# A change to a kernel

A Trainium2 kernel in Tile for eight cores. Each change is traced through the code before it is run; then its result is given, and at the end why.

## The inputs

From the reference program:

~~~python
kernel_name = 'mk_prb_d1_jaxref_r8_989fe9'
_drawn_inputs = setup_float32
def setup_float32(seed: int=0):
    np.random.seed(seed)
    _w = jnp.asarray
    def _L0_attn_setup():
        import jax, jax.numpy as jnp
        import numpy as np
        H = 16
        TOPK_RATIO = 0.05
        LN_EPS = 1e-05
        def _layernorm(t, gamma, beta):
            mu = t.mean(-1, keepdims=True)
            var = t.var(-1, keepdims=True)
            return (t - mu) * jax.lax.rsqrt(var + LN_EPS) * gamma + beta
        key = jax.random.key(0)
        ks = jax.random.split(key, 4)
        B, N, C = (2, 256, 128)
        x = jax.random.normal(ks[0], (B, N, C), dtype=jnp.float32)
        Wqkv = jax.random.normal(ks[1], (3 * C, C), dtype=jnp.float32) * (1.0 / np.sqrt(C))
        Wproj = jax.random.normal(ks[2], (C, C), dtype=jnp.float32) * (1.0 / np.sqrt(C))
        return {'x': x, 'Wqkv': Wqkv, 'bqkv': jnp.zeros((3 * C,), jnp.float32), 'q_gamma': jnp.ones((C // H,), jnp.float32), 'q_beta': jnp.zeros((C // H,), jnp.float32), 'k_gamma': jnp.ones((C // H,), jnp.float32), 'k_beta': jnp.zeros((C // H,), jnp.float32), 'alpha': jnp.full((H,), 0.5, jnp.float32), 'Wproj': Wproj, 'bproj': jnp.zeros((C,), jnp.float32)}
    _L0_attn_in = _L0_attn_setup()
    def _L0_ffn_setup():
        import jax, jax.numpy as jnp
        import numpy as np
        NUM_OPS, B, T, D = (8, 8, 64, 128)
        key = jax.random.key(0)
        k1, k2, k3, k4 = jax.random.split(key, 4)
        x = jax.random.normal(k1, (B, T, D), dtype=jnp.float32)
        W = jax.random.normal(k2, (NUM_OPS, D, D), dtype=jnp.float32) * 0.02
        b = jnp.zeros((NUM_OPS, D), dtype=jnp.float32)
        logits = 0.001 * jax.random.normal(k3, (NUM_OPS,), dtype=jnp.float32)
        u = jax.random.uniform(k4, (NUM_OPS,), dtype=jnp.float32, minval=1e-06, maxval=1.0 - 1e-06)
        return {'x': x, 'W': W, 'b': b, 'logits': logits, 'u': u}
    _L0_ffn_in = _L0_ffn_setup()
    _d = {'L0_attn_x': _L0_attn_in['x'], 'L0_attn_Wqkv': _L0_attn_in['Wqkv'], 'L0_attn_bqkv': _L0_attn_in['bqkv'], 'L0_attn_q_gamma': _L0_attn_in['q_gamma'], 'L0_attn_q_beta': _L0_attn_in['q_beta'], 'L0_attn_k_gamma': _L0_attn_in['k_gamma'], 'L0_attn_k_beta': _L0_attn_in['k_beta'], 'L0_attn_alpha': _L0_attn_in['alpha'], 'L0_attn_Wproj': _L0_attn_in['Wproj'], 'L0_attn_bproj': _L0_attn_in['bproj'], 'L0_ffn_W': _L0_ffn_in['W'], 'L0_ffn_b': _L0_ffn_in['b'], 'L0_ffn_logits': _L0_ffn_in['logits'], 'L0_ffn_u': _L0_ffn_in['u']}
    _x0 = _d['L0_attn_x']
    _d['L0_attn_x'] = jax.random.normal(jax.random.fold_in(jax.random.key(0), 1), (32, 256, 128), dtype=_x0.dtype)
    del _x0
    return _d
def setup_float32(seed=0):
    import zlib
    import numpy as np
    out = dict(_drawn_inputs(seed))
    spreads = {'L0_attn_bqkv': (0.0, 0.1),
     'L0_attn_q_gamma': (1.0, 0.2),
     'L0_attn_q_beta': (0.0, 0.1),
     'L0_attn_k_gamma': (1.0, 0.2),
     'L0_attn_k_beta': (0.0, 0.8),
     'L0_attn_alpha': (0.5, 0.6),
     'L0_attn_bproj': (0.0, 0.1),
     'L0_ffn_b': (0.0, 0.1)}
    factors = {}
    for name, (base, spread) in spreads.items():
        noise = np.random.default_rng([zlib.crc32(name.encode()), seed]).standard_normal(out[name].shape)
        drawn = base * np.exp(spread * noise) if base else spread * noise
        out[name] = jnp.asarray(drawn.astype(out[name].dtype))
    for name, factor in factors.items():
        out[name] = (out[name] * factor).astype(out[name].dtype)
    return out
def setup_inputs():
    return {k: jnp.asarray(v).astype(jnp.bfloat16) for k, v in setup_float32(0).items()}
~~~

## The kernel

This version passes the check below.

~~~python
import numpy as np
import ml_dtypes
import concourse.bass as bass
from concourse import mybir
F32, F16, BF16 = mybir.dt.float32, mybir.dt.float16, mybir.dt.bfloat16
ALU = mybir.AluOpType
AF = mybir.ActivationFunctionType
AX = mybir.AxisListType
NB = 4
SCALE = 1.0 / float(np.sqrt(8.0))
EPS = 1e-5
def input_shard_spec():
    return {"L0_attn_x": (("core_a", "core_b", "hbm"), None, None)}
def kernel(tc, ins, outs):
    nc = tc.nc
    V, A, G, T, S = nc.vector, nc.scalar, nc.gpsimd, nc.tensor, nc.sync
    x, out = ins["L0_attn_x"], outs[0]
    blk = (np.arange(128)[:, None] // 8 == np.arange(128)[None, :] // 8).astype(np.float32)
    eye = np.eye(128, dtype=np.float32)
    c16 = nc.inline_tensor(np.concatenate([eye, eye - blk / 8, blk], 1).astype(np.float16), name="c16")
    c32 = nc.inline_tensor((blk / 8).astype(np.float32), name="c32")
    pad = np.zeros((128, 2, 4, 32), np.float32)
    for j in range(4):
        pad[:, 0, j, 8 * j:8 * j + 8] = 1.0
        pad[:, 1, j, 8 * j:8 * j + 8] = 2e-8
    cbf = nc.inline_tensor(pad.reshape(128, 256).astype(ml_dtypes.bfloat16), name="cbf")
    io8 = nc.inline_tensor(np.tile(np.arange(8, dtype=np.float32), (128, 1)), name="io8")
    def dram_ap(t, off, ap):
        base = t[tuple(slice(None) for _ in t.shape)]
        return bass.AP(base.tensor, base.offset + off, ap)
    with (
        tc.sbuf_pool(name="const", bufs=1) as cp,
        tc.sbuf_pool(name="batch", bufs=2) as bp,
        tc.sbuf_pool(name="work", bufs=4) as wp,
        tc.psum_pool(name="ps", bufs=1) as pp,
    ):
        A.preload_act_table_set("natural_log_exp_and_others")
        xts = []
        for b in range(NB):
            xt = cp.tile([128, 2, 128], BF16, name=f"xt{b}")
            xts.append(xt)
        S.dma_start(out=xts[0][:], in_=x[0].rearrange("(p t) c -> p t c", t=2))
        k16 = cp.tile([128, 3, 128], F16, name="k16")
        A.dma_start(out=k16[:], in_=c16[:, :].rearrange("p (a b) -> p a b", a=3))
        ident, cmat, bmask = k16[:, 0, :], k16[:, 1, :], k16[:, 2, :]
        wq = cp.tile([128, 3, 128], BF16, name="wq")
        S.dma_start(out=wq[:], in_=ins["L0_attn_Wqkv"].rearrange("(s o) c -> o s c", s=3))
        bavg = cp.tile([128, 128], F32, name="bavg")
        A.dma_start(out=bavg[:], in_=c32[:, :])
        bqk = cp.tile([128, 2], BF16, name="bqk")
        S.dma_start(out=bqk[:], in_=dram_ap(ins["L0_attn_bqkv"], 0, [[1, 128], [128, 2]]))
        gbb = cp.tile([128, 4], BF16, name="gbb")
        for i, nm in enumerate(("L0_attn_q_gamma", "L0_attn_k_gamma", "L0_attn_q_beta", "L0_attn_k_beta")):
            (S if i % 2 else A).dma_start(out=gbb[:, i:i + 1], in_=dram_ap(ins[nm], 0, [[0, 16], [1, 8], [1, 1]]))
        for b in range(1, NB):
            S.dma_start(out=xts[b][:], in_=x[b].rearrange("(p t) c -> p t c", t=2))
        onesp = cp.tile([128, 2, 4, 32], BF16, name="onesp")
        S.dma_start(out=onesp[:], in_=cbf[:, :].rearrange("p (a j c) -> p a j c", a=2, j=4))
        bv = cp.tile([128, 128], BF16, name="bv")
        S.dma_start(out=bv[:], in_=dram_ap(ins["L0_attn_bqkv"], 256, [[0, 128], [1, 128]]))
        wp_ = cp.tile([128, 128], BF16, name="wp_")
        S.dma_start(out=wp_[:], in_=ins["L0_attn_Wproj"][:, :])
        wb = cp.tile([128, 8, 256], BF16, name="wb")
        S.dma_start(out=wb[:, :, 0:128], in_=ins["L0_ffn_W"].rearrange("n d e -> d n e"))
        A.dma_start(out=wb[:, :, 128:256], in_=dram_ap(ins["L0_ffn_b"], 0, [[0, 128], [128, 8], [1, 128]]))
        bpr = cp.tile([128, 128], BF16, name="bpr")
        S.dma_start(out=bpr[:], in_=dram_ap(ins["L0_attn_bproj"], 0, [[0, 128], [1, 128]]))
        alb = cp.tile([128, 1], BF16, name="alb")
        A.dma_start(out=alb[:], in_=dram_ap(ins["L0_attn_alpha"], 0, [[1, 16], [0, 8], [1, 1]]))
        lu = cp.tile([128, 2, 8], BF16, name="lu")
        S.dma_start(out=lu[:, 0, :], in_=dram_ap(ins["L0_ffn_logits"], 0, [[0, 128], [1, 8]]))
        A.dma_start(out=lu[:, 1, :], in_=dram_ap(ins["L0_ffn_u"], 0, [[0, 128], [1, 8]]))
        iota = cp.tile([128, 8], F32, name="iota")
        A.dma_start(out=iota[:], in_=io8[:, :])
        epst = cp.tile([128, 1], F32, name="epst")
        V.memset(epst[:], EPS)
        gb = cp.tile([128, 4], F32, name="gb")
        V.tensor_copy(gb[:], gbb[:])
        KP = [cp.tile([128, 4, 256], F16, name=f"KP{b}") for b in range(NB)]
        QP = [cp.tile([128, 4, 256], F16, name=f"QP{b}") for b in range(NB)]
        for b in range(NB):
            G.memset(KP[b][:], 1.0)
        QTM = [cp.tile([128, 2, 4, 4, 32], F16, name=f"QTM{b}") for b in range(2)]
        VP = [cp.tile([128, 2, 16, 32], BF16, name=f"VP{b}") for b in range(2)]
        VS = [cp.tile([128, 2, 132], BF16, name=f"VS{b}") for b in range(2)]
        for b in range(2):
            G.memset(QTM[b][:], 0.0)
            G.memset(VP[b][:], 0.0)
            G.memset(VS[b][:], 1.0)
        pw = pp.tile([128, 512], F32, name="ms", tag="ms", bufs=2)
        T.matmul(pw[:, 0:128], lhsT=wq[:, 0, :], rhs=cmat, start=True, stop=True)
        T.matmul(pw[:, 128:256], lhsT=wq[:, 1, :], rhs=cmat, start=True, stop=True)
        T.matmul(pw[:, 256:384], lhsT=wq[:, 2, :], rhs=ident, start=True, stop=True)
        T.matmul(pw[:, 384:386], lhsT=cmat, rhs=bqk[:], start=True, stop=True)
        wqk = cp.tile([128, 256], F16, name="wqk")
        A.copy(out=wqk[:], in_=pw[:, 0:256])
        wv = cp.tile([128, 128], BF16, name="wv")
        A.copy(out=wv[:], in_=pw[:, 256:384])
        bqc = cp.tile([128, 2], F32, name="bqc")
        A.copy(out=bqc[:], in_=pw[:, 384:386])
        late = {}
        def late_consts():
            pw2 = pp.tile([128, 512], F32, name="ms", tag="ms", bufs=2)
            T.matmul(pw2[:, 0:128], lhsT=wp_[:], rhs=ident, start=True, stop=True)
            wpt = cp.tile([128, 128], BF16, name="wpt")
            A.copy(out=wpt[:], in_=pw2[:, 0:128])
            yield
            al = cp.tile([128, 6], F32, name="al")
            A.activation(al[:, 0:1], alb[:], AF.Abs)
            A.activation(al[:, 1:2], al[:, 0:1], AF.Exp, scale=-1.0)
            A.activation(al[:, 2:3], alb[:], AF.Sign)
            yield
            V.tensor_scalar(al[:, 1:2], al[:, 1:2], 1.0, None, op0=ALU.add)
            V.reciprocal(al[:, 3:4], al[:, 1:2])
            V.tensor_scalar(al[:, 3:4], al[:, 3:4], -0.5, None, op0=ALU.add)
            V.tensor_tensor(al[:, 3:4], al[:, 3:4], al[:, 2:3], op=ALU.mult)
            V.tensor_scalar(al[:, 4:5], al[:, 3:4], 0.5, None, op0=ALU.add)
            V.tensor_scalar(al[:, 5:6], al[:, 3:4], -1.0, 0.5, op0=ALU.mult, op1=ALU.add)
            late.update(wpt=wpt, a=al[:, 4:5], na=al[:, 5:6])
            yield
            lm = cp.tile([128, 8], F32, name="lm")
            V.max(out=lm[:], in_=lu[:, 0, :])
            el = cp.tile([128, 8], F32, name="el")
            A.activation(el[:], lu[:, 0, :], AF.Exp, bias=lm[:, 0:1], scale=-1.0)
            lnu = cp.tile([128, 8], F32, name="lnu")
            A.activation(lnu[:], lu[:, 1, :], AF.Ln)
            yield
            sc = cp.tile([128, 8], F32, name="sc")
            V.tensor_tensor(sc[:], el[:], lnu[:], op=ALU.mult)
            sm = cp.tile([128, 8], F32, name="sm")
            V.max(out=sm[:], in_=sc[:])
            si = cp.tile([128, 8], mybir.dt.uint32, name="si")
            V.max_index(out=si[:], in_max=sm[:], in_values=sc[:])
            sif = cp.tile([128, 1], F32, name="sif")
            V.tensor_copy(sif[:], si[:, 0:1])
            oh = cp.tile([128, 8], F32, name="oh")
            V.tensor_scalar(oh[:], iota[:], sif[:], None, op0=ALU.is_equal)
            yield
            wsel = cp.tile([128, 256], F32, name="wsel")
            wtmp = cp.tile([128, 256], F32, name="wtmp")
            G.tensor_scalar(wsel[:], wb[:, 0, :], oh[:, 0:1], 1.0, op0=ALU.mult, op1=ALU.mult)
            for i in range(1, 8):
                yield
                G.tensor_scalar(wtmp[:], wb[:, i, :], oh[:, i:i + 1], 1.0, op0=ALU.mult, op1=ALU.mult)
                G.tensor_tensor(wsel[:], wsel[:], wtmp[:], op=ALU.add)
            wf = cp.tile([128, 128], BF16, name="wf")
            G.tensor_copy(wf[:], wsel[:, 0:128])
            bsum = cp.tile([128, 128], F32, name="bsum")
            G.tensor_tensor(bsum[:], wsel[:, 128:256], bpr[:], op=ALU.add)
            late.update(wf=wf, bsum=bsum)
        st = {}
        every = [cp.tile([128, 8, 256], BF16, name=f"every{b}") for b in range(NB)]
        def prologue(b):
            s = st[b] = {}
            xt = xts[b]
            bs = bp.tile([128, 2, 6], F32, name="bs")
            mv = bp.tile([128, 2, 2], F32, name="mv")
            for t in range(2):
                V.bn_stats(out=bs[:, t, :], in_=xt[:, t, :])
            for t in range(2):
                V.bn_aggr(out=mv[:, t, :], in_=bs[:, t, :])
            yield
            rs = bp.tile([128, 2], F32, name="rs")
            A.activation(rs[:], mv[:, :, 1], AF.Ln, bias=epst[:])
            A.activation(rs[:], rs[:], AF.Exp, scale=-0.5)
            yield
            nm = bp.tile([128, 2], F32, name="nm")
            V.scalar_tensor_tensor(nm[:], mv[:, :, 0], -1.0, rs[:], op0=ALU.mult, op1=ALU.mult)
            xn = bp.tile([128, 2, 128], F16, name="xn")
            for t in range(2):
                V.tensor_scalar(xn[:, t, :], xt[:, t, :], rs[:, t:t + 1], nm[:, t:t + 1], op0=ALU.mult, op1=ALU.add)
            yield
            pt = pp.tile([128, 2, 128], F16, name="pt", tag="ms", bufs=2)
            xnT = s["xnT"] = bp.tile([128, 256], F16, name="xnT", bufs=4)
            for t in range(2):
                T.transpose(pt[:, t, :], xn[:, t, :], ident)
            A.copy(out=xnT[:], in_=pt[:])
            yield
            pq = pp.tile([128, 2, 256], F32, name="pq", tag="ms", bufs=2)
            for i in range(2):
                T.matmul(pq[:, i, :], lhsT=wqk[:, 128 * i:128 * i + 128], rhs=xnT[:], start=True, stop=True)
            sq = bp.tile([128, 2, 256], F32, name="sq")
            for i in range(2):
                A.activation(sq[:, i, :], pq[:, i, :], AF.Square, bias=bqc[:, i:i + 1])
            yield
            pv = pp.tile([128, 2, 256], F32, name="pv", tag="ms", bufs=2)
            T.matmul(pv[:], lhsT=bavg[:], rhs=sq[:], start=True, stop=True)
            rq = bp.tile([128, 2, 256], F32, name="rq")
            A.activation(rq[:], pv[:], AF.Ln, bias=epst[:])
            A.activation(rq[:], rq[:], AF.Exp, scale=-0.5)
            yield
            qn = bp.tile([128, 2, 256], F32, name="qn")
            qk = bp.tile([128, 2, 256], F16, name="qk")
            for i in range(2):
                V.scalar_tensor_tensor(qn[:, i, :], pq[:, i, :], bqc[:, i:i + 1], rq[:, i, :], op0=ALU.add, op1=ALU.mult)
                G.tensor_scalar(qk[:, i, :], qn[:, i, :], gb[:, i:i + 1], gb[:, 2 + i:3 + i], op0=ALU.mult, op1=ALU.add)
            yield
            for j in range(4):
                for g in range(4):
                    for i in range(2):
                        dst = (QP if i == 0 else KP)[b]
                        eng = S if (b or (g + i) % 2 == 0) else A
                        eng.dma_start(out=dst[32 * g:32 * g + 8, j, :], in_=qk[32 * g + 8 * j:32 * g + 8 * j + 8, i, :])
            ptk = pp.tile([128, 2, 2, 128], F16, name="ptk", tag="ms", bufs=2)
            for t in range(2):
                for i in range(2):
                    T.transpose(ptk[:, t, i, :], qk[:, i, 128 * t:128 * t + 128], ident)
            yield
            qtm = QTM[b % 2]
            for t in range(2):
                A.copy(out=qtm[:, t, :, :, 0:8].rearrange("p j g d -> p g j d"),
                       in_=ptk[:, t, 0, :].rearrange("p (g j d) -> p g j d", g=4, j=4))
            mx = bp.tile([128, 64], F32, name="mx")
            tk = ptk[:].rearrange("p t i (h d) -> p (t i h) d", d=8)
            V.tensor_reduce(mx[:], tk, axis=AX.X, op=ALU.max)
            yield
            ls = bp.tile([128, 64, 8], F16, name="ls")
            V.tensor_tensor(ls[:], tk, mx[:].unsqueeze(2).to_broadcast([128, 64, 8]), op=ALU.subtract)
            ex = bp.tile([128, 2, 2, 128], F16, name="ex")
            A.activation(ex[:], ls[:].rearrange("p (t i h) d -> p t i (h d)", t=2, i=2), AF.Exp)
            yield
            sk = bp.tile([128, 2, 16], F32, name="sk")
            V.tensor_reduce(sk[:], ex[:, :, 1, :].rearrange("p t (h d) -> p t h d", d=8), axis=AX.X, op=ALU.add)
            V.reciprocal(sk[:], sk[:])
            pvv = pp.tile([128, 2, 128], F32, name="pvv", tag="ms", bufs=2)
            for t in range(2):
                T.matmul(pvv[:, t, :], lhsT=xnT[:, 128 * t:128 * t + 128], rhs=wv[:], start=True, stop=True)
            yield
            kf = bp.tile([128, 2, 16, 8], F16, name="kf")
            for t in range(2):
                G.tensor_tensor(kf[:, t], ex[:, t, 1, :].rearrange("p (h d) -> p h d", d=8),
                                sk[:, t, :].unsqueeze(2).to_broadcast([128, 16, 8]), op=ALU.mult)
            vs, vp = VS[b % 2], VP[b % 2]
            for t in range(2):
                V.tensor_tensor(vs[:, t, 0:128], pvv[:, t, :], bv[:], op=ALU.add)
            yield
            for t in range(2):
                a = vp[:, t]
                dst = bass.AP(a.tensor, a.offset, [list(a.ap[0]), [128, 4], [40, 4], [1, 8]])
                G.tensor_copy(dst, vs[:, t, 0:128].rearrange("p (g j d) -> p g j d", g=4, j=4))
            pkv = pp.tile([128, 132], F32, name="pkv", tag="ms", bufs=2)
            for t in range(2):
                T.matmul(pkv[:, 0:129], lhsT=kf[:, t].rearrange("p h d -> p (h d)"), rhs=vs[:, t, 0:129], start=(t == 0), stop=(t == 1))
            yield
            kvb = bp.tile([128, 128], BF16, name="kvb")
            V.tensor_tensor(kvb[:], pkv[:, 0:128], bmask, op=ALU.mult)
            ks = bp.tile([128, 1], F32, name="ks")
            V.tensor_scalar(ks[:], pkv[:, 128:129], 1e-6, None, op0=ALU.add)
            ksb = bp.tile([128, 128], F16, name="ksb")
            V.tensor_scalar(ksb[:], bmask, ks[:], None, op0=ALU.mult)
            pe = pp.tile([128, 2, 128], F16, name="pe", tag="ms", bufs=2)
            for t in range(2):
                T.transpose(pe[:, t, :], ex[:, t, 0, :], ident)
            eqT = bp.tile([128, 256], F16, name="eqT")
            A.copy(out=eqT[:], in_=pe[:])
            yield
            pl = pp.tile([128, 2, 256], F32, name="pl", tag="ms", bufs=2)
            T.matmul(pl[:, 0, :], lhsT=kvb[:], rhs=eqT[:], start=True, stop=True)
            T.matmul(pl[:, 1, :], lhsT=ksb[:], rhs=eqT[:], start=True, stop=True)
            rl = bp.tile([128, 256], F32, name="rl")
            A.activation(rl[:], pl[:, 1, :], AF.Ln)
            A.activation(rl[:], rl[:], AF.Exp, scale=-1.0)
            yield
            ol = s["ol"] = bp.tile([128, 256], F32, name="ol", bufs=3)
            V.scalar_tensor_tensor(ol[:], pl[:, 0, :], late["na"], rl[:], op0=ALU.mult, op1=ALU.mult)
        U = {}
        def scores(u, g):
            b, j = divmod(u, 4)
            qp, kp = QP[b], KP[b]
            if g == 0:
                U[u] = dict(m8=wp.tile([128, 2, 4, 16], F32, name="m8"), es=[])
            ps = U[u]["ps", g] = pp.tile([128, 2, 256], F32, name="sc", tag="sc", bufs=2)
            for t in range(2):
                T.matmul(ps[:, t, :], lhsT=qp[32 * g:32 * g + 8, j, 128 * t:128 * t + 128],
                         rhs=kp[32 * g:32 * g + 8, j, :], start=True, stop=True)
        def topk(u, g):
            ps, m8 = U[u].pop(("ps", g)), U[u]["m8"]
            s2 = wp.tile([128, 2, 256], F32, name="s2")
            for t in range(2):
                V.max(out=m8[:, t, g, 0:8], in_=ps[:, t, :])
            for t in range(2):
                V.match_replace(out=s2[:, t, :], in_to_replace=m8[:, t, g, 0:8], in_values=ps[:, t, :], imm_value=-3.0e38)
            for t in range(2):
                V.max(out=m8[:, t, g, 8:16], in_=s2[:, t, :])
        def stats(u):
            b, j = divmod(u, 4)
            m8, qtm = U[u]["m8"], QTM[b % 2]
            v1, v12, v13 = m8[:, :, :, 0], m8[:, :, :, 11], m8[:, :, :, 12]
            q8, q9, q10 = (qtm[:, :, j, :, r] for r in (8, 9, 10))
            mg = wp.tile([128, 2, 4], F32, name="mg")
            A.activation(mg[:], v1, AF.Abs, scale=4e-6)
            G.tensor_scalar(q8, v1, -1.0, 1.0, op0=ALU.mult, op1=ALU.mult)
            w = wp.tile([128, 2, 4], F32, name="w")
            G.tensor_tensor(w[:], v12, v13, op=ALU.add)
            G.tensor_scalar(w[:], w[:], -0.5, 0.0, op0=ALU.mult, op1=ALU.add)
            G.tensor_tensor(w[:], w[:], mg[:], op=ALU.add)
            G.tensor_tensor(w[:], w[:], q8, op=ALU.subtract)
            G.tensor_copy(q9, w[:])
            G.tensor_tensor(q10, w[:], q9, op=ALU.subtract)
        def stats_t(u):
            b, j = divmod(u, 4)
            qtm = QTM[b % 2]
            pqa = pp.tile([128, 2, 128], F16, name="pqa", tag="pqa", bufs=1)
            for t in range(2):
                T.transpose(pqa[:, t, :], qtm[:, t, j].rearrange("p g r -> p (g r)"), ident)
            qa = U[u]["qa"] = wp.tile([128, 256], F16, name="qa", bufs=2)
            A.copy(out=qa[:], in_=pqa[:])
        def weights(u, g, last):
            b, j = divmod(u, 4)
            kp, qa = KP[b], U[u]["qa"]
            pE = pp.tile([128, 2, 256], F32, name="st", tag="st", bufs=2)
            for mh in range(2):
                T.matmul(pE[:, mh, :], lhsT=kp[32 * g:32 * g + 9, j, 128 * mh:128 * mh + 128],
                         rhs=qa[32 * g:32 * g + 9, :], start=True, stop=True)
            e = wp.tile([128, 2, 256], F16, name="e", bufs=12)
            A.activation(e[:], pE[:], AF.Exp, scale=SCALE)
            pT = pp.tile([128, 2, 256], F32, name="st", tag="st", bufs=2)
            for mh in range(2):
                T.matmul(pT[:, mh, :], lhsT=kp[32 * g:32 * g + 11, j, 128 * mh:128 * mh + 128],
                         rhs=qa[32 * g:32 * g + 11, :], start=True, stop=True)
            sg = wp.tile([128, 2, 256], F16, name="sg", bufs=6)
            A.activation(sg[:], pT[:], AF.Sign)
            em = wp.tile([128, 2, 256], F16, name="em", bufs=12)
            (V if last else G).tensor_tensor(em[:], e[:], sg[:], op=ALU.mult)
            U[u]["es"].append((e, em))
        def av_mm(u, mh):
            b, j = divmod(u, 4)
            if j == 0 and mh == 0:
                st[b]["av"] = pp.tile([128, 2, 256], F32, name="av", tag="av", bufs=1)
            av, es = st[b]["av"], U[u]["es"]
            for (which, src, slot) in (("v", 0, 0), ("v", 1, 0), ("o", 0, 1), ("o", 1, 1), ("z", 0, 1)):
                for g in range(4):
                    h = 4 * g + j
                    lhsT = VP[b % 2][:, mh, h, :] if which == "v" else onesp[:, 0 if which == "o" else 1, j, :]
                    first = j == 0 and mh == 0 and which == "v" and src == 0
                    last = j == 3 and mh == 1 and (which, src) in (("v", 1), ("z", 0))
                    T.matmul(av[32 * g:32 * g + 32, slot, :], lhsT=lhsT, rhs=es[g][src][:, mh, :],
                             start=first, stop=last, skip_group_check=True)
        def epilogue(b, cc):
            s = st[b]
            av = s["av"]
            rd = bp.tile([128, 256], F32, name="rd")
            A.activation(rd[:], av[:, 1, :], AF.Ln)
            A.activation(rd[:], rd[:], AF.Exp, scale=-1.0)
            yield
            o1 = bp.tile([128, 256], F32, name="o1")
            V.scalar_tensor_tensor(o1[:], av[:, 0, :], late["a"], rd[:], op0=ALU.mult, op1=ALU.mult)
            oT = bp.tile([128, 256], BF16, name="oT")
            (V if b == NB - 1 else G).tensor_tensor(oT[:], o1[:], s["ol"][:], op=ALU.add)
            yield
            xr = bp.tile([128, 2, 128], F32, name="xr")
            for t in range(2):
                G.tensor_tensor(xr[:, t, :], xts[b][:, t, :], late["bsum"][:], op=ALU.add)
            pf = pp.tile([128, 2, 128], F32, name="pf", tag="ms", bufs=2)
            for t in range(2):
                T.matmul(pf[:, t, :], lhsT=s["xnT"][:, 128 * t:128 * t + 128], rhs=late["wf"][:], start=True, stop=False)
                T.matmul(pf[:, t, :], lhsT=oT[:, 128 * t:128 * t + 128], rhs=late["wpt"][:], start=False, stop=True)
            yield
            fin = bp.tile([128, 2, 128], BF16, name="fin")
            V.tensor_tensor(fin[:], pf[:], xr[:], op=ALU.add)
            yield
            cc.remote_dma_broadcast_einops(every[b][:], fin[:].rearrange("p t c -> p (t c)"), remote_sem=cc.sems[b], repeat="R p f -> S p R f")
            cc.wait_inc(cc.sems[b], 16, acquire=[every[b][:]])
            S.dma_start(out=out.rearrange("(r b) (p t) c -> b p r (t c)", b=NB, t=2)[b], in_=every[b][:])
        NU = 4 * NB
        LB, LV = 6, 12
        with (
            tc.manual_schedule(),
            tc.collective(replica_groups=[list(range(8))], shared_outs=[e[:] for e in every], sems=NB) as cc,
        ):
            pro0 = prologue(0)
            for _ in range(8):
                next(pro0)
            gens = [late_consts(), pro0]
            scores(0, 0)
            for i in range(4 * NU + LV + 2):
                u, g = divmod(i, 4)
                if i + 1 < 4 * NU:
                    scores(*divmod(i + 1, 4))
                if i < 4 * NU:
                    topk(u, g)
                if g == 0 and 1 <= u <= NU:
                    stats(u - 1)
                if g == 1 and 1 <= u <= NU:
                    stats_t(u - 1)
                if 0 <= i - LB < 4 * NU:
                    weights(*divmod(i - LB, 4), last=i >= 4 * NU)
                k = i - LV + 2
                if k >= 0 and k % 4 in (0, 1) and k // 4 < NU:
                    av_mm(k // 4, k % 4)
                    if k % 16 == 13:
                        gens.append(epilogue(k // 16, cc))
                        continue
                if i % 16 == 5 and i // 16 + 1 < NB:
                    gens.append(prologue(i // 16 + 1))
                for gen in list(gens):
                    for _ in range(2 if i < 5 else 1):
                        if next(gen, 1) is not None:
                            gens.remove(gen)
                            break
            for gen in gens:
                for _ in gen:
                    pass
~~~

## The check

Each version is built for the chip and then run in the instruction-level simulator with its race detector on. The run must end, and the outputs must be finite and agree with the reference within bounds. A version can fail by a data race, a semaphore race, a deadlock, NaN or inf, wrong values, a read of memory that it has not written, or a refusal by the build. The simulator fills memory that was never written with NaN and refuses most reads of bytes that still belong to an earlier tile. Tile gives a tile its slot at its first write; tiles of one tag take their slots in the order in which the code first writes them, while other ready work may be reordered; a deadlock over slots is found when the kernel is built.

## Change 1, to the kernel above

~~~diff
--- before.py
+++ after.py
@@ -17,69 +17,76 @@
     x, out = ins["L0_attn_x"], outs[0]
     blk = (np.arange(128)[:, None] // 8 == np.arange(128)[None, :] // 8).astype(np.float32)
     eye = np.eye(128, dtype=np.float32)
+    sel = np.zeros((128, 4, 128), np.float32)
+    for g in range(4):
+        for j in range(4):
+            for d in range(8):
+                sel[32 * g + 8 * j + d, j, 32 * g + d] = 1.0
+    one_rows = np.zeros((128, 1), np.float32)
+    for g in range(4):
+        one_rows[32 * g + 8:32 * g + 11] = 1.0
     c16 = nc.inline_tensor(np.concatenate([eye, eye - blk / 8, blk], 1).astype(np.float16), name="c16")
-    c32 = nc.inline_tensor((blk / 8).astype(np.float32), name="c32")
+    cs16 = nc.inline_tensor(sel.reshape(128, 512).astype(np.float16), name="cs16")
+    c32 = nc.inline_tensor(np.concatenate([blk / 8, one_rows, np.tile(np.arange(8, dtype=np.float32), (128, 1))], 1), name="c32")
     pad = np.zeros((128, 2, 4, 32), np.float32)
     for j in range(4):
         pad[:, 0, j, 8 * j:8 * j + 8] = 1.0
         pad[:, 1, j, 8 * j:8 * j + 8] = 2e-8
     cbf = nc.inline_tensor(pad.reshape(128, 256).astype(ml_dtypes.bfloat16), name="cbf")
-    io8 = nc.inline_tensor(np.tile(np.arange(8, dtype=np.float32), (128, 1)), name="io8")
-    def dram_ap(t, off, ap):
-        base = t[tuple(slice(None) for _ in t.shape)]
-        return bass.AP(base.tensor, base.offset + off, ap)
     with (
         tc.sbuf_pool(name="const", bufs=1) as cp,
         tc.sbuf_pool(name="batch", bufs=2) as bp,
         tc.sbuf_pool(name="work", bufs=4) as wp,
         tc.psum_pool(name="ps", bufs=1) as pp,
     ):
+        xts = [cp.tile([128, 2, 128], BF16, name=f"xt{b}") for b in range(NB)]
+        S.dma_start(out=xts[0][:], in_=x[0].rearrange("(p t) c -> p t c", t=2))
+        wq = cp.tile([128, 3, 128], BF16, name="wq")
+        A.dma_start(out=wq[:], in_=ins["L0_attn_Wqkv"].rearrange("(s o) c -> o s c", s=3))
+        k16 = cp.tile([128, 3, 128], F16, name="k16")
+        S.dma_start(out=k16[:], in_=c16[:, :].rearrange("p (a b) -> p a b", a=3))
+        ident, cmat, bmask = k16[:, 0, :], k16[:, 1, :], k16[:, 2, :]
         A.preload_act_table_set("natural_log_exp_and_others")
-        xts = []
-        for b in range(NB):
-            xt = cp.tile([128, 2, 128], BF16, name=f"xt{b}")
-            xts.append(xt)
-        S.dma_start(out=xts[0][:], in_=x[0].rearrange("(p t) c -> p t c", t=2))
-        k16 = cp.tile([128, 3, 128], F16, name="k16")
-        A.dma_start(out=k16[:], in_=c16[:, :].rearrange("p (a b) -> p a b", a=3))
-        ident, cmat, bmask = k16[:, 0, :], k16[:, 1, :], k16[:, 2, :]
-        wq = cp.tile([128, 3, 128], BF16, name="wq")
-        S.dma_start(out=wq[:], in_=ins["L0_attn_Wqkv"].rearrange("(s o) c -> o s c", s=3))
-        bavg = cp.tile([128, 128], F32, name="bavg")
-        A.dma_start(out=bavg[:], in_=c32[:, :])
-        bqk = cp.tile([128, 2], BF16, name="bqk")
-        S.dma_start(out=bqk[:], in_=dram_ap(ins["L0_attn_bqkv"], 0, [[1, 128], [128, 2]]))
-        gbb = cp.tile([128, 4], BF16, name="gbb")
-        for i, nm in enumerate(("L0_attn_q_gamma", "L0_attn_k_gamma", "L0_attn_q_beta", "L0_attn_k_beta")):
-            (S if i % 2 else A).dma_start(out=gbb[:, i:i + 1], in_=dram_ap(ins[nm], 0, [[0, 16], [1, 8], [1, 1]]))
-        for b in range(1, NB):
-            S.dma_start(out=xts[b][:], in_=x[b].rearrange("(p t) c -> p t c", t=2))
+        rw = cp.tile([1, 640], BF16, name="rw")
+        off, o = {}, 0
+        for nm in ("L0_attn_bqkv", "L0_attn_q_gamma", "L0_attn_k_gamma", "L0_attn_q_beta", "L0_attn_k_beta",
+                   "L0_attn_alpha", "L0_attn_bproj", "L0_ffn_logits", "L0_ffn_u"):
+            n = ins[nm].shape[0]
+            off[nm] = (o, n)
+            o += n
+        def row(nm, lo=0, n=None):
+            a, m = off[nm]
+            return rw[0:1, a + lo:a + lo + (m if n is None else n)]
+        def load_row(eng, nm):
+            eng.dma_start(out=row(nm), in_=ins[nm][:].unsqueeze(0))
+        load_row(S, "L0_attn_bqkv")
+        kc32 = cp.tile([128, 137], F32, name="kc32")
+        A.dma_start(out=kc32[:], in_=c32[:, :])
+        bavg, onerow, iota = kc32[:, 0:128], kc32[:, 128:129], kc32[:, 129:137]
+        for nm in ("L0_attn_k_gamma", "L0_attn_k_beta", "L0_attn_q_gamma", "L0_attn_q_beta"):
+            load_row(S, nm)
+        ksel = cp.tile([128, 4, 128], F16, name="ksel")
+        S.dma_start(out=ksel[:], in_=cs16[:, :].rearrange("p (j c) -> p j c", j=4))
+        S.dma_start(out=xts[1][:], in_=x[1].rearrange("(p t) c -> p t c", t=2))
+        wp_ = cp.tile([128, 128], BF16, name="wp_")
+        S.dma_start(out=wp_[:], in_=ins["L0_attn_Wproj"][:, :])
+        load_row(S, "L0_attn_alpha")
         onesp = cp.tile([128, 2, 4, 32], BF16, name="onesp")
         S.dma_start(out=onesp[:], in_=cbf[:, :].rearrange("p (a j c) -> p a j c", a=2, j=4))
-        bv = cp.tile([128, 128], BF16, name="bv")
-        S.dma_start(out=bv[:], in_=dram_ap(ins["L0_attn_bqkv"], 256, [[0, 128], [1, 128]]))
-        wp_ = cp.tile([128, 128], BF16, name="wp_")
-        S.dma_start(out=wp_[:], in_=ins["L0_attn_Wproj"][:, :])
-        wb = cp.tile([128, 8, 256], BF16, name="wb")
-        S.dma_start(out=wb[:, :, 0:128], in_=ins["L0_ffn_W"].rearrange("n d e -> d n e"))
-        A.dma_start(out=wb[:, :, 128:256], in_=dram_ap(ins["L0_ffn_b"], 0, [[0, 128], [128, 8], [1, 128]]))
-        bpr = cp.tile([128, 128], BF16, name="bpr")
-        S.dma_start(out=bpr[:], in_=dram_ap(ins["L0_attn_bproj"], 0, [[0, 128], [1, 128]]))
-        alb = cp.tile([128, 1], BF16, name="alb")
-        A.dma_start(out=alb[:], in_=dram_ap(ins["L0_attn_alpha"], 0, [[1, 16], [0, 8], [1, 1]]))
-        lu = cp.tile([128, 2, 8], BF16, name="lu")
-        S.dma_start(out=lu[:, 0, :], in_=dram_ap(ins["L0_ffn_logits"], 0, [[0, 128], [1, 8]]))
-        A.dma_start(out=lu[:, 1, :], in_=dram_ap(ins["L0_ffn_u"], 0, [[0, 128], [1, 8]]))
-        iota = cp.tile([128, 8], F32, name="iota")
-        A.dma_start(out=iota[:], in_=io8[:, :])
+        for nm in ("L0_ffn_logits", "L0_ffn_u", "L0_attn_bproj"):
+            load_row(S, nm)
+        wb = cp.tile([128, 8, 128], BF16, name="wb")
+        S.dma_start(out=wb[:], in_=ins["L0_ffn_W"].rearrange("n d e -> d n e"))
+        fb = cp.tile([8, 128], BF16, name="fb")
+        S.dma_start(out=fb[:], in_=ins["L0_ffn_b"][:, :])
+        for b in range(2, NB):
+            S.dma_start(out=xts[b][:], in_=x[b].rearrange("(p t) c -> p t c", t=2))
         epst = cp.tile([128, 1], F32, name="epst")
         V.memset(epst[:], EPS)
-        gb = cp.tile([128, 4], F32, name="gb")
-        V.tensor_copy(gb[:], gbb[:])
+        ones = cp.tile([1, 128], BF16, name="ones")
+        V.memset(ones[:], 1.0)
         KP = [cp.tile([128, 4, 256], F16, name=f"KP{b}") for b in range(NB)]
         QP = [cp.tile([128, 4, 256], F16, name=f"QP{b}") for b in range(NB)]
-        for b in range(NB):
-            G.memset(KP[b][:], 1.0)
         QTM = [cp.tile([128, 2, 4, 4, 32], F16, name=f"QTM{b}") for b in range(2)]
         VP = [cp.tile([128, 2, 16, 32], BF16, name=f"VP{b}") for b in range(2)]
         VS = [cp.tile([128, 2, 132], BF16, name=f"VS{b}") for b in range(2)]
@@ -87,17 +94,29 @@
             G.memset(QTM[b][:], 0.0)
             G.memset(VP[b][:], 0.0)
             G.memset(VS[b][:], 1.0)
-        pw = pp.tile([128, 512], F32, name="ms", tag="ms", bufs=2)
+        pw = pp.tile([128, 512], F32, name="pw", tag="st", bufs=2)
         T.matmul(pw[:, 0:128], lhsT=wq[:, 0, :], rhs=cmat, start=True, stop=True)
         T.matmul(pw[:, 128:256], lhsT=wq[:, 1, :], rhs=cmat, start=True, stop=True)
         T.matmul(pw[:, 256:384], lhsT=wq[:, 2, :], rhs=ident, start=True, stop=True)
-        T.matmul(pw[:, 384:386], lhsT=cmat, rhs=bqk[:], start=True, stop=True)
+        pc = pp.tile([128, 16], F32, name="pc", tag="st", bufs=2)
+        for i in range(2):
+            T.matmul(pc[:, i:i + 1], lhsT=row("L0_attn_bqkv", 128 * i, 128), rhs=ones[0:1, 0:1], start=True, stop=True)
         wqk = cp.tile([128, 256], F16, name="wqk")
         A.copy(out=wqk[:], in_=pw[:, 0:256])
+        bqk = cp.tile([128, 2], BF16, name="bqk")
+        A.copy(out=bqk[:], in_=pc[:, 0:2])
+        T.matmul(pc[:, 8:10], lhsT=cmat, rhs=bqk[:], start=True, stop=True)
+        bqc = cp.tile([128, 2], F32, name="bqc")
         wv = cp.tile([128, 128], BF16, name="wv")
-        A.copy(out=wv[:], in_=pw[:, 256:384])
-        bqc = cp.tile([128, 2], F32, name="bqc")
-        A.copy(out=bqc[:], in_=pw[:, 384:386])
+        gb = cp.tile([128, 4], F32, name="gb")
+        def more_consts():
+            A.copy(out=bqc[:], in_=pc[:, 8:10])
+            rx = cp.tile([1, 4, 16, 8], BF16, name="rx")
+            V.tensor_copy(rx[:], row("L0_attn_q_gamma", 0, 32).rearrange("p (i d) -> p i d", i=4).unsqueeze(2).to_broadcast([1, 4, 16, 8]))
+            for i in range(4):
+                T.matmul(pc[:, 2 + i:3 + i], lhsT=rx[0:1, i].rearrange("p a d -> p (a d)"), rhs=ones[0:1, 0:1], start=True, stop=True)
+            V.tensor_copy(gb[:], pc[:, 2:6])
+            A.copy(out=wv[:], in_=pw[:, 256:384])
         late = {}
         def late_consts():
             pw2 = pp.tile([128, 512], F32, name="ms", tag="ms", bufs=2)
@@ -106,6 +125,16 @@
             A.copy(out=wpt[:], in_=pw2[:, 0:128])
             yield
             al = cp.tile([128, 6], F32, name="al")
+            pa = pp.tile([128, 32], F32, name="pa", tag="ms", bufs=2)
+            ax = cp.tile([1, 16, 8], BF16, name="ax")
+            G.tensor_copy(ax[:], row("L0_attn_alpha").unsqueeze(2).to_broadcast([1, 16, 8]))
+            T.matmul(pa[:, 0:1], lhsT=ax[:].rearrange("p a d -> p (a d)"), rhs=ones[0:1, 0:1], start=True, stop=True)
+            T.matmul(pa[:, 8:16], lhsT=ones[:], rhs=row("L0_ffn_logits"), start=True, stop=True)
+            T.matmul(pa[:, 16:24], lhsT=ones[:], rhs=row("L0_ffn_u"), start=True, stop=True)
+            lu = cp.tile([128, 2, 8], F32, name="lu")
+            A.copy(out=lu[:].rearrange("p a b -> p (a b)"), in_=pa[:, 8:24])
+            alb = cp.tile([128, 1], F32, name="alb")
+            A.copy(out=alb[:], in_=pa[:, 0:1])
             A.activation(al[:, 0:1], alb[:], AF.Abs)
             A.activation(al[:, 1:2], al[:, 0:1], AF.Exp, scale=-1.0)
             A.activation(al[:, 2:3], alb[:], AF.Sign)
@@ -134,20 +163,24 @@
             sif = cp.tile([128, 1], F32, name="sif")
             V.tensor_copy(sif[:], si[:, 0:1])
             oh = cp.tile([128, 8], F32, name="oh")
-            V.tensor_scalar(oh[:], iota[:], sif[:], None, op0=ALU.is_equal)
-            yield
-            wsel = cp.tile([128, 256], F32, name="wsel")
-            wtmp = cp.tile([128, 256], F32, name="wtmp")
+            V.tensor_scalar(oh[:], iota, sif[:], None, op0=ALU.is_equal)
+            oh16 = cp.tile([128, 8], F16, name="oh16")
+            V.tensor_scalar(oh16[:], iota, sif[:], None, op0=ALU.is_equal)
+            yield
+            po = pp.tile([8, 128], F16, name="po", tag="ms", bufs=2)
+            T.transpose(po[:], oh16[:], ident)
+            ohT = cp.tile([8, 128], BF16, name="ohT")
+            A.copy(out=ohT[:], in_=po[:])
+            wsel = cp.tile([128, 128], F32, name="wsel")
+            wtmp = cp.tile([128, 128], F32, name="wtmp")
             G.tensor_scalar(wsel[:], wb[:, 0, :], oh[:, 0:1], 1.0, op0=ALU.mult, op1=ALU.mult)
             for i in range(1, 8):
                 yield
                 G.tensor_scalar(wtmp[:], wb[:, i, :], oh[:, i:i + 1], 1.0, op0=ALU.mult, op1=ALU.mult)
                 G.tensor_tensor(wsel[:], wsel[:], wtmp[:], op=ALU.add)
             wf = cp.tile([128, 128], BF16, name="wf")
-            G.tensor_copy(wf[:], wsel[:, 0:128])
-            bsum = cp.tile([128, 128], F32, name="bsum")
-            G.tensor_tensor(bsum[:], wsel[:, 128:256], bpr[:], op=ALU.add)
-            late.update(wf=wf, bsum=bsum)
+            G.tensor_copy(wf[:], wsel[:])
+            late.update(wf=wf, ohT=ohT)
         st = {}
         every = [cp.tile([128, 8, 256], BF16, name=f"every{b}") for b in range(NB)]
         def prologue(b):
@@ -193,14 +226,18 @@
             qk = bp.tile([128, 2, 256], F16, name="qk")
             for i in range(2):
                 V.scalar_tensor_tensor(qn[:, i, :], pq[:, i, :], bqc[:, i:i + 1], rq[:, i, :], op0=ALU.add, op1=ALU.mult)
-                G.tensor_scalar(qk[:, i, :], qn[:, i, :], gb[:, i:i + 1], gb[:, 2 + i:3 + i], op0=ALU.mult, op1=ALU.add)
-            yield
-            for j in range(4):
-                for g in range(4):
-                    for i in range(2):
-                        dst = (QP if i == 0 else KP)[b]
-                        eng = S if (b or (g + i) % 2 == 0) else A
-                        eng.dma_start(out=dst[32 * g:32 * g + 8, j, :], in_=qk[32 * g + 8 * j:32 * g + 8 * j + 8, i, :])
+                (G if b else V).tensor_scalar(qk[:, i, :], qn[:, i, :], gb[:, i:i + 1], gb[:, 2 + i:3 + i], op0=ALU.mult, op1=ALU.add)
+            yield
+            for i in (1, 0):
+                for jj in range(2):
+                    pz = pp.tile([128, 2, 256], F32, name="pz", tag="ms", bufs=2)
+                    for j2 in range(2):
+                        T.matmul(pz[:, j2, :], lhsT=ksel[:, 2 * jj + j2, :], rhs=qk[:, i, :], start=True, stop=True)
+                    if i:
+                        A.activation(KP[b][:, 2 * jj:2 * jj + 2, :], pz[:], AF.Identity, bias=onerow)
+                    else:
+                        A.copy(out=QP[b][:, 2 * jj:2 * jj + 2, :], in_=pz[:])
+                yield
             ptk = pp.tile([128, 2, 2, 128], F16, name="ptk", tag="ms", bufs=2)
             for t in range(2):
                 for i in range(2):
@@ -224,7 +261,8 @@
             V.reciprocal(sk[:], sk[:])
             pvv = pp.tile([128, 2, 128], F32, name="pvv", tag="ms", bufs=2)
             for t in range(2):
-                T.matmul(pvv[:, t, :], lhsT=xnT[:, 128 * t:128 * t + 128], rhs=wv[:], start=True, stop=True)
+                T.matmul(pvv[:, t, :], lhsT=xnT[:, 128 * t:128 * t + 128], rhs=wv[:], start=True, stop=False)
+                T.matmul(pvv[:, t, :], lhsT=ones[:], rhs=row("L0_attn_bqkv", 256, 128), start=False, stop=True)
             yield
             kf = bp.tile([128, 2, 16, 8], F16, name="kf")
             for t in range(2):
@@ -232,7 +270,7 @@
                                 sk[:, t, :].unsqueeze(2).to_broadcast([128, 16, 8]), op=ALU.mult)
             vs, vp = VS[b % 2], VP[b % 2]
             for t in range(2):
-                V.tensor_tensor(vs[:, t, 0:128], pvv[:, t, :], bv[:], op=ALU.add)
+                A.copy(out=vs[:, t, 0:128], in_=pvv[:, t, :])
             yield
             for t in range(2):
                 a = vp[:, t]
@@ -348,16 +386,16 @@
             oT = bp.tile([128, 256], BF16, name="oT")
             (V if b == NB - 1 else G).tensor_tensor(oT[:], o1[:], s["ol"][:], op=ALU.add)
             yield
-            xr = bp.tile([128, 2, 128], F32, name="xr")
-            for t in range(2):
-                G.tensor_tensor(xr[:, t, :], xts[b][:, t, :], late["bsum"][:], op=ALU.add)
             pf = pp.tile([128, 2, 128], F32, name="pf", tag="ms", bufs=2)
             for t in range(2):
                 T.matmul(pf[:, t, :], lhsT=s["xnT"][:, 128 * t:128 * t + 128], rhs=late["wf"][:], start=True, stop=False)
+                T.matmul(pf[:, t, :], lhsT=ident, rhs=xts[b][:, t, :], start=False, stop=False)
+                T.matmul(pf[:, t, :], lhsT=late["ohT"][:], rhs=fb[:], start=False, stop=False)
+                T.matmul(pf[:, t, :], lhsT=ones[:], rhs=row("L0_attn_bproj"), start=False, stop=False)
                 T.matmul(pf[:, t, :], lhsT=oT[:, 128 * t:128 * t + 128], rhs=late["wpt"][:], start=False, stop=True)
             yield
             fin = bp.tile([128, 2, 128], BF16, name="fin")
-            V.tensor_tensor(fin[:], pf[:], xr[:], op=ALU.add)
+            A.copy(out=fin[:], in_=pf[:])
             yield
             cc.remote_dma_broadcast_einops(every[b][:], fin[:].rearrange("p t c -> p (t c)"), remote_sem=cc.sems[b], repeat="R p f -> S p R f")
             cc.wait_inc(cc.sems[b], 16, acquire=[every[b][:]])
@@ -369,8 +407,10 @@
             tc.collective(replica_groups=[list(range(8))], shared_outs=[e[:] for e in every], sems=NB) as cc,
         ):
             pro0 = prologue(0)
-            for _ in range(8):
+            for k in range(10):
                 next(pro0)
+                if k == 3:
+                    more_consts()
             gens = [late_consts(), pro0]
             scores(0, 0)
             for i in range(4 * NU + LV + 2):
~~~

### Trace

1. Hunks in order.
 - Constants: `sel`, `one_rows`, `cs16` are added. `c32` widens to 137 columns and `io8` and `dram_ap` go.
 - Loads: replicated-row DMAs become one row tile `rw [1,640]`. `kc32`, `ksel`, `fb`, `ones` are new, and the `KP` memset goes.
 - `pw` and the new `pc` take PSUM tag "st" (bufs=2). `more_consts` fills `bqc`, `gb`, `wv`.
 - `late_consts`: `pa` and `po` in tag "ms" (bufs=2), and `ohT`.
 - Prologue: the 32 placement DMAs become `pz` matmuls in "ms" with two extra yields. The V bias becomes a matmul, and `vs` is copied on ScalarE.
 - Epilogue: `xr` goes, three matmuls join `pf`, and `fin` moves from VectorE to ScalarE.
 - Start: ten `next(pro0)` calls, with `more_consts()` at k == 3.

2. Row offsets. bqkv 0..384, q_gamma 384, k_gamma 392, q_beta 400, k_beta 408, alpha 416..432, bproj 432..560, logits 560..568, u 568..576. All fit in 640. `row("L0_attn_q_gamma", 0, 32)` spans the four 8-vectors in the order `gb` is indexed by (`i`, `2 + i`). Each slice is loaded by its own `load_row` before its reader. `rx` gives element (i, a, d), so channel 8a+d gets vector[d], and `ax` gives channel 8h+d alpha[h]. Both match the removed access patterns.

3. KP without the memset: are rows 8..10 still one? `sel[32g+8j+d, j, 32g+d] = 1`, so `pz` row 32g+d is qk row 32g+8j+d and every other row is 0. `bias=onerow` adds 1 at 32g+8..10 and 0 at rows 0..7. `weights` reads up to `32 * g + 11` exclusive. The trips jj=0,1 cover j 0..3, so all of KP and QP is written. An fp16 value times 1.0 in fp32 returns exactly to fp16. `pz` is 2×256×4 = 2048 bytes, one bank.

4. PSUM totals: ms 2, sc 2, pqa 1, st 2, av 1, so 8 banks. `pc` holds single-matmul groups in disjoint columns. By the Trainium skill's PSUM page, a `first_mm` clears bits, not data, so columns 0..1 and 8..9 survive later groups. In `pvv` and `pf` the t=0 group ends before t=1 opens, so no open partial sum loses its bits.

5. Start order. The fourth `next` is the transpose into `xnT`, then `more_consts` writes `bqc` and `gb`. The fifth reads `bqc` in Square and the seventh reads `gb`. The tenth writes `ptk`, and `scores(0, 0)` follows both `pz` segments. `pw` and `pc` get their last readers here, before the first `pE`.

6. Do the two extra yields make QP late for a later batch? `prologue(2)` starts at i=21. At i=23, k=13 takes `continue`. Segments: 1 at 21, 2 at 22, 3 at 24, 4 at 25, 5 at 26, 6 at 27, 7 at 28, KP at 29, QP at 30. `scores(8, 0)` is issued at i=31. QTM is written in segment 11 (i=32) and `stats(8)` runs at i=36. VP is written at i=36 and its first `av_mm` is at i=42. Tight, but in order.

7. Epilogue arithmetic. `ident` by `xts[b][:, t, :]` gives the residual. `ohT [8,128]` by `fb [8,128]` picks the bias row, `po` being `oh16 [128,8]` transposed, F16 to F16. `ones` by the bproj row gives the last bias. Same sum as before, with bf16 biases exact under a factor of 1.0.

8. Slots of "ms" at the start. At i=0 `ptk` holds one and `pw2`, then `pa`, take the other, each freed by ScalarE copies that precede the next write. At i=2 `po` comes before `pkv`; `pvv` was freed by the `vs` copies at i=1. Nothing circular.

9. Slots of "ms" where an epilogue meets a prologue: i=21 appends `prologue(2)`, i=23 appends `epilogue(0)`, so the prologue comes first in `gens`.
 - i=24: `xn` in the prologue; `rd` in the epilogue. `pl` of batch 1 is released by `ol`.
 - i=25: `pt`, freed by `A.copy(out=xnT...)`.
 - i=26: `pq` takes a slot, then the epilogue's `pf` takes the other.
 - i=27: prologue segment 6 comes first: `T.matmul(pv[:]...)`, then `A.activation(rq[:], pv[:], AF.Ln...)`. After it comes epilogue segment 4: `fin`.
 `pv` is a third tile. `pq` is last read by `V.scalar_tensor_tensor(qn...)` at i=28, which needs `rq`, hence `pv`. So `pv` can only take the slot of `pf`, whose last reader is `fin`.

10. Who runs `fin`? Before: `V.tensor_tensor(fin[:], pf[:], xr[:]...)`. VectorE has nothing at i=27 that waits for `pv`, so it reaches `fin`, frees `pf`, and `pv` proceeds. Now: `A.copy(out=fin[:], in_=pf[:])`. On ScalarE the two `rq` activations stand before it in code order. The Trainium skill states that ScalarE's queue is strict FIFO. If the code's order per engine is kept, `rq` waits for `pv`, `pv` for the release of `pf`, `pf` for `fin`, and `fin` stands behind `rq`: a cycle. The next meeting, at i=37 and 39 with `prologue(3)` and `epilogue(1)`, has the same shape.

11. Can order break the cycle? If the scheduler may lift ready ScalarE work, `fin` is ready once `pf` is complete and may precede `rq`. The loop runs under `tc.manual_schedule()`, whose effect on order is not in the printed lines. Its name and the hand-placed interleaving suggest that per-engine code order is kept. The passing code, with `pv` written ahead of `fin`, fits per-engine order because `fin` was on another engine. So the cycle is likely, but not certain.

12. Remaining moves. `vs` on ScalarE frees `pvv` at segment 14 (i=35 for batch 2), when no epilogue is open. `fb` and `wb` are loaded before their uses. `dram_ap`, `bv`, `bpr` and `gbb` have no remaining reader. No operand of GpSimd lies in PSUM.

13. Weighing. Values, first writes and bank count all close. The single open fault is the slot cycle among `pq`, `pf` and `pv` at i=27, created by moving `fin` behind `rq` on ScalarE; it would be met as a deadlock when slots are assigned in the build. The forecast is a deadlock, with a pass if ready work on ScalarE is reordered inside the manual schedule.

Verdict before the run: it deadlocks (chance of passing: 40 in 100).

### Result

The version deadlocked.

~~~text
concourse.bass_interp.DeadlockException: Deadlock detected!
Tile pv_1357 (needed by I-1358, InstMatmult from kernel.py::220) is waiting for a slot of tag 'ms' of pool 'ps' (bufs=2); all of that tag's slots are held by pf_1303, pq_1297.
If the tiles on a line above must be live at the same time, raise bufs= for their tag or give some of them another tag.
Core 0, ins I-1360, InstActivation from kernel.py::222 deadlocked waiting for instruction I-1358, InstMatmult from kernel.py::220 to complete in instruction I-1360
Core 0, ins I-1361, InstActivation from kernel.py::223 deadlocked waiting for instruction I-1360, InstActivation from kernel.py::222 to complete in instruction I-1361
Core 0, ins I-1363, InstTensorCopy from kernel.py::398 deadlocked waiting for instruction I-1361, InstActivation from kernel.py::223 to start in instruction I-1363
Core 0, ins I-1365, InstMatmult from kernel.py::312 deadlocked waiting for instruction I-1358, InstMatmult from kernel.py::220 to start in instruction I-1365
Core 0, ins I-1366, InstMatmult from kernel.py::312 deadlocked waiting for instruction I-1365, InstMatmult from kernel.py::312 to start in instruction I-1366
Core 0, ins I-1375, InstActivation from kernel.py::329 deadlocked waiting for instruction I-1363, InstTensorCopy from kernel.py::398 to start in instruction I-1375
Core 0, ins I-1380, InstTensorTensor from kernel.py::334 deadlocked waiting for instruction I-1375, InstActivation from kernel.py::329 to complete in instruction I-1380
Core 0, ins I-1381, InstTensorTensor from kernel.py::335 deadlocked waiting for instruction I-1380, InstTensorTensor from kernel.py::334 to complete in instruction I-1381
Core 0, ins I-1382, InstTensorCopy from kernel.py::336 deadlocked waiting for instruction I-1381, InstTensorTensor from kernel.py::335 to complete in instruction I-1382
Core 0, ins I-1383, InstTensorTensor from kernel.py::337 deadlocke
~~~

## Trying a fix

Steps 9 and 10 found it: `pv_1357` lacks an "ms" slot held by `pq_1297` and `pf_1303`; `fin` (I-1363) waits behind the `rq` activations I-1360 and I-1361, which need I-1358. The evacuation of `pf` can move to another engine; VectorE did it before. The message is cut.

~~~diff
--- before.py
+++ after.py
@@ -396,5 +396,5 @@
             yield
             fin = bp.tile([128, 2, 128], BF16, name="fin")
-            A.copy(out=fin[:], in_=pf[:])
+            V.tensor_copy(fin[:], pf[:])
             yield
             cc.remote_dma_broadcast_einops(every[b][:], fin[:].rearrange("p t c -> p (t c)"), remote_sem=cc.sems[b], repeat="R p f -> S p R f")
~~~

On VectorE nothing ahead of `fin` at i=27 waits for `pv`, so `pf` is read, its slot goes to `pv`, and the `rq` activations follow. The meeting at i=43, batch 3 with epilogue 1, closes likewise. No tile, slot or PSUM bank is added, and the copy rounds the same fp32 sum to bf16. The remaining risk is a fault hidden behind the deadlock, in the new constants or bias matmuls; recounted, their values and later slots hold. Chance of passing: 87 in 100.

The patched version passed the check.

The run confirms that `V.tensor_copy(fin[:], pf[:])` closes the fault and that no later one shows in the check; the patched version was not run on a chip. The patch cures it and adds no order. It gives up one piece of the change, `fin` on ScalarE. Stepping the epilogue before the prologue in `gens` would also put `fin` ahead of `rq`; no run tested that.

## Why change 1 failed

A tile's slot comes free only after its last reader. That reader must not stand, in its own engine's order, behind work that waits for a tile needing the same slot. `tc.manual_schedule()`, under which the loop runs, makes that order, the hand-placed order of the loop, binding here.

What protected the first kernel, with the same three 'ms' tiles, was `V.tensor_tensor(fin[:], pf[:], xr[:], op=ALU.add)`: VectorE had nothing waiting on `pv` ahead of it.

On a chip. The build stops while the instructions are being ordered, so no program exists and nothing reaches a chip.

The trace in hindsight. The forecast was right, and by the true cause. Steps 9 and 10 decided it and hold.

Steps 11 and 13 left the effect of `tc.manual_schedule()` open, as "likely, but not certain". The result settles it here: `fin` was not lifted ahead of `rq`. The failing run did not reach the second meeting (`prologue(3)` from i=37, `epilogue(1)` appended at i=39, `pv` and `fin` both at i=43). The patched version passes through it.

To carry over. When a tile's last reader moves to another engine under `tc.manual_schedule()`, check whether earlier work on that engine waits for a slot of the tag that this tile still holds.
